# A change to a kernel

A Trainium2 kernel in raw Bass. Each change is traced through the code before it is run; then its result is given, and at the end why.

## The reference

~~~python
import numpy as np
import jax
import jax.numpy as jnp
def _softmax(x, axis=-1):
    return jax.nn.softmax(x, axis=axis)
def _gelu(x):
    return jax.nn.gelu(x, approximate=True)
def _silu(x):
    return jax.nn.silu(x)
def _sigmoid(x):
    return jax.nn.sigmoid(x)
def _layernorm(x, axis=-1, eps=1e-05):
    m = jnp.mean(x, axis=axis, keepdims=True)
    v = jnp.var(x, axis=axis, keepdims=True)
    return (x - m) / jnp.sqrt(v + eps)
def _scatter_add(tgt, idx, src, axis=0):
    return tgt.at[idx].add(src)
def _segment_sum(src, seg, n):
    return jax.ops.segment_sum(src, seg, n)
kernel_name = 'mk_adj_resnorm_d1_adj_r2_49085e'
def setup_inputs(seed: int=0):
    np.random.seed(seed)
    _w = jnp.asarray
    def _rec_inputs():
        import jax
        import jax.numpy as jnp
        _gk = jax.random.key(seed)
        x = -0.0006008 + 1.001 * jax.random.normal(jax.random.fold_in(_gk, 1), (8192, 128), jnp.float32)
        _a = jax.random.bernoulli(jax.random.fold_in(_gk, 2), 0.000976562, (8192, 8192))
        _a = jnp.logical_or(_a, jnp.eye(8192, dtype=bool))
        _af = _a.astype(jnp.float32)
        _af = _af * jax.random.uniform(jax.random.fold_in(_gk, 3), (8192, 8192), jnp.float32, 0.05, 1)
        adj = _af
        return (x, adj)
    x, adj = _rec_inputs()
    def _L0_gnn_setup():
        import jax, jax.numpy as jnp
        import numpy as np
        N = 5000
        F = 128
        key = jax.random.key(seed)
        k1, k2 = jax.random.split(key)
        x = jax.random.normal(k1, (N, F), dtype=jnp.float32)
        A = jax.random.uniform(k2, (N, N), dtype=jnp.float32)
        W = jnp.ones((F,), dtype=jnp.float32)
        return {'input': x, 'A': A, 'W': W}
    _L0_gnn_all = _L0_gnn_setup()
    _L0_gnn_in = {k: v for k, v in _L0_gnn_all.items() if k in ('W',)}
    del _L0_gnn_all
    return {'x': x, 'adj': adj, 'L0_gnn_W': _L0_gnn_in['W']}
def reference(x, adj, L0_gnn_W):
    import jax
    import jax.numpy as jnp
    def _L0_gnn_ref(input, A, W):
        import jax, jax.numpy as jnp
        import numpy as np
        N = 5000
        F = 128
        hidden = input * W
        return A @ hidden
    x = _layernorm(x + _L0_gnn_ref(x, adj, L0_gnn_W), axis=-1)
    return x
_drawn_inputs = setup_inputs
def setup_inputs(seed=0):
    import zlib
    import numpy as np
    out = dict(_drawn_inputs(seed))
    spreads = {'L0_gnn_W': (1.0, 0.2)}
    factors = {}
    for name, (base, spread) in spreads.items():
        noise = np.random.default_rng([zlib.crc32(name.encode()), seed]).standard_normal(out[name].shape)
        drawn = base * np.exp(spread * noise) if base else spread * noise
        out[name] = jnp.asarray(drawn.astype(out[name].dtype))
    for name, factor in factors.items():
        out[name] = (out[name] * factor).astype(out[name].dtype)
    return out
~~~

## The kernel

This version passes the check below.

~~~python
from contextlib import ExitStack
import concourse.bass as bass
from concourse import mybir
F32 = mybir.dt.float32
F32R = mybir.dt.float32r
U16 = mybir.dt.uint16
ALU = mybir.AluOpType
ACT = mybir.ActivationFunctionType
P = 128
ROWS = 512
CHUNKS = 4
EPS = 1e-5
LINE = 2048
RAW = 6
HI = 3
LO = 3
XSEMS = 4
OUT = 2
BANKS = 7
FIRST = 6
QUARTERS = 18
HALVED = 30
FINE = 4
LAG = 3
APART = 10
LAP = 3
WARM = (7, 3)
LAST = 2
ON_PE = 1
COPY_AFTER = 2
PLANES_AFTER = 3
DMA_TURN_AFTER = 4 + RAW
JOIN_AFTER = 11
RESIDUAL_AFTER = 12
SOONER = 2
STATS_AFTER = 13
VARIANCE_AFTER = 14
ROOT_AFTER = 16
NORM_AFTER = 17
ROWS_AFTER = 19
STORE_AFTER = 27
def tile_at(t, tpg):
    if t < FIRST * tpg:
        return t % FIRST, t // FIRST
    return t // tpg, t % tpg
def resnorm_program(nc, x, head, adj, w, ident, xT, out):
    _, TPG, F = x.shape
    F //= CHUNKS
    TILES = QUARTERS + adj.shape[0]
    GROUPS = TILES // TPG
    BLOCKS = ROWS // P
    assert F == P and GROUPS == TPG and CHUNKS * F == ROWS
    assert FINE <= FIRST and QUARTERS % RAW == 0 and HALVED % RAW == 0 and FIRST < BANKS
    PACED = QUARTERS + HALVED
    assert LAG < CHUNKS
    assert (GROUPS - 1 - FIRST) % LAP == 0 and LAP * TPG % HI == 0 and LAP * TPG % LO == 0
    assert FIRST * TPG % HI == 0 and FIRST * TPG % LO == 0 and ON_PE == 1 and FIRST >= BANKS - 1
    def last_tile(g):
        return FIRST * (TPG - 1) + g if g < FIRST else (g + 1) * TPG - 1
    def epilogue_from(g):
        if g == 0:
            return last_tile(FIRST - 1)
        return max(last_tile(g), epilogue_from(g - 1) + APART)
    def by_dma(g):
        return g < GROUPS - ON_PE
    def epilogue_of(t, after):
        return [g for g in range(GROUPS - 1) if epilogue_from(g) + after == t]
    def turned_of(t, after):
        return [g for g in range(GROUPS - 1)
                if epilogue_from(g) + after - (SOONER if g == GROUPS - 2 else 0) == t]
    def parts(n):
        return [slice(i * CHUNKS // n, (i + 1) * CHUNKS // n) for i in range(n)]
    def loads(t):
        return parts(CHUNKS if t < QUARTERS else 2 if t < PACED else 1)
    def pieces(t):
        return parts(CHUNKS if t < FINE else 2 if t < PACED else 1)
    def high_pieces(t):
        return parts(CHUNKS if t < PACED else 1)
    def made(t, i=None):
        done = sum(len(pieces(u)) for u in range(min(t, PACED))) + max(t - PACED, 0)
        return done + (len(pieces(t)) if i is None else i + 1)
    def high_made(t, chunks):
        done = sum(len(high_pieces(u)) for u in range(min(t, PACED))) + max(t - PACED, 0)
        return done + (chunks.stop if t < PACED else 1)
    def whole_high_made(t):
        return t + (PACED * (CHUNKS - 1) + 1)
    def whole_made(t):
        return t + (FINE * CHUNKS + (PACED - FINE) * 2 + 1 - PACED)
    def turn_of(g, b0=0):
        return g - (GROUPS - ON_PE) + (2 if b0 else 1)
    WHOLE = [(g, 0, BLOCKS) for g in range(GROUPS - 1)]
    HALVES = [(GROUPS - 1, 0, BLOCKS // 2), (GROUPS - 1, BLOCKS // 2, BLOCKS)]
    def unit(g, b0):
        return g + (1 if b0 else 0)
    def last_bank(h):
        return (GROUPS + h) % BANKS
    with ExitStack() as ctx:
        def sb(name, shape, dt=F32, align=LINE):
            return ctx.enter_context(nc.sbuf_tensor(name, shape, dt, align_bytes=align))
        def sem(name):
            return ctx.enter_context(nc.semaphore(name))
        x_sb = sb("x_sb", [P, TPG, CHUNKS * F])
        x_hi = sb("x_hi", [P, TPG, CHUNKS * F], F32R)
        x_lo = sb("x_lo", [P, TPG, CHUNKS * F], F32R)
        raw = sb("raw", [P, RAW, CHUNKS, ROWS])
        a_hi = sb("a_hi", [P, HI, CHUNKS, ROWS], F32R)
        a_lo = sb("a_lo", [P, LO, CHUNKS, ROWS], F32R)
        yT = sb("yT", [P, ROWS])
        planes = sb("planes", [P, 2, ROWS], U16)
        turned_planes = sb("turned_planes", [P, 2 * BLOCKS, F], U16)
        z = sb("z", [P, BLOCKS * F])
        o_sb = sb("o_sb", [P, OUT, BLOCKS, F])
        ident_sb = sb("ident_sb", [P, P])
        w_sb = sb("w_sb", [P, 1], align=32)
        stats = sb("stats", [P, BLOCKS, 6], align=32)
        moments = sb("moments", [P, BLOCKS, 2], align=32)
        neg_half = sb("neg_half", [P, BLOCKS], align=32)
        root = sb("root", [P, BLOCKS], align=32)
        rstd0 = sb("rstd0", [P, BLOCKS], align=32)
        newton = sb("newton", [P, BLOCKS], align=32)
        shift = sb("shift", [P, BLOCKS], align=32)
        rstd = sb("rstd", [P, BLOCKS], align=32)
        neg_mean = sb("neg_mean", [P, 1], align=32)
        centred = sb("centred", [P, F], align=32)
        eps = sb("eps", [P, 1], align=32)
        sums = ctx.enter_context(nc.psum_tensor("sums", [P, BANKS, ROWS], F32))
        turned = ctx.enter_context(nc.psum_tensor("turned", [P, BLOCKS * F], F32))
        def last_turned(b):
            return turned if b < BLOCKS // 2 else sums[:, last_bank(b)]
        def z_of(g, b):
            return (z if by_dma(g) else turned if g < GROUPS - 1 else last_turned(b))[:, b * F:(b + 1) * F]
        def halves_of(words):
            return words[:, :].bitcast(U16).rearrange("p (r h) -> p h r", h=2)
        consts_loaded = sem("consts_loaded")
        x_loaded = [sem(f"x_loaded{i}") for i in range(XSEMS)]
        xT_loaded = sem("xT_loaded")
        quarter_loaded = [[sem(f"quarter_loaded{s}_{c}") for c in range(CHUNKS)] for s in range(RAW)]
        half_loaded = [[sem(f"half_loaded{s}_{h}") for h in range(2)] for s in range(RAW)]
        tile_loaded = [sem(f"tile_loaded{s}") for s in range(RAW)]
        first_x_loaded = sem("first_x_loaded")
        zeros_made = sem("zeros_made")
        x_hi_made = sem("x_hi_made")
        x_lo_made = sem("x_lo_made")
        hi_made = sem("hi_made")
        lo_made = sem("lo_made")
        tile_used = sem("tile_used")
        weighed = sem("weighed")
        planes_made = sem("planes_made")
        planes_turned = sem("planes_turned")
        banks_left = sem("banks_left")
        z_joined = sem("z_joined")
        z_made = sem("z_made")
        sums_turned = sem("sums_turned")
        early_turned = sem("early_turned")
        hi_used = sem("hi_used")
        neg_mean_made = sem("neg_mean_made")
        centred_made = sem("centred_made")
        last_row_made = sem("last_row_made")
        eps_made = sem("eps_made")
        half_summed = sem("half_summed")
        half_joined = sem("half_joined")
        stats_made = sem("stats_made")
        moments_made = sem("moments_made")
        neg_half_made = sem("neg_half_made")
        root_made = sem("root_made")
        rstd0_made = sem("rstd0_made")
        newton_made = sem("newton_made")
        rstd_made = sem("rstd_made")
        shift_made = sem("shift_made")
        rows_made = sem("rows_made")
        end_rows_made = sem("end_rows_made")
        rows_stored = [sem(f"rows_stored{i}") for i in range(OUT)]
        CONSTS = 2 * 16
        def out_free(g):
            return rows_stored[g % OUT], 16 * (g // OUT)
        def piece_landed(t, i):
            if t < QUARTERS:
                return quarter_loaded[t % RAW][i], 16 * (t // RAW + 1)
            if t < PACED:
                return half_loaded[t % RAW][i], 16 * ((t - QUARTERS) // RAW + 1)
            return tile_loaded[t % RAW], 16 * ((t - PACED) // RAW + 1)
        def hi_of(t, chunks):
            if t < TILES - 2:
                return a_hi[:, t % HI, chunks]
            return (x_lo if t == TILES - 1 else x_hi)[:, 0:CHUNKS][:, chunks]
        def lo_of(t, chunks):
            if t < TILES - 1:
                return a_lo[:, t % LO, chunks]
            return x_lo[:, CHUNKS:2 * CHUNKS][:, chunks]
        block = ctx.enter_context(nc.Block())
        @block.sync
        def _(sp):
            def load_x(k):
                if k >= XSEMS:
                    sp.wait_ge(x_hi_made, k - XSEMS + 2)
                fs = slice(F if k == 0 else 0, CHUNKS * F)
                sp.dma_start(x_sb[:, k, fs], x[:, k, fs]).then_inc(x_loaded[k % XSEMS], 16)
            def load(t):
                if t >= RAW:
                    sp.wait_ge(lo_made, made(t - RAW))
                for i, cs in enumerate(loads(t)):
                    landed, _ = piece_landed(t, i)
                    if t >= QUARTERS:
                        sp.dma_start(raw[:, t % RAW, cs], adj[t - QUARTERS, :, cs]).then_inc(landed, 16)
                    elif (t, i) != (0, 0):
                        sp.dma_start(raw[:, t % RAW, i], head[t, i]).then_inc(landed, 16)
            def store(g, b0, b1):
                if b0 == 0:
                    sp.wait_ge(rows_made, g * BLOCKS + b1)
                else:
                    sp.wait_ge(end_rows_made, b1 - b0)
                sp.dma_start(out[g, :, b0:b1], o_sb[:, g % OUT, b0:b1]).then_inc(rows_stored[g % OUT], 16)
            def turn(g):
                sp.wait_ge(planes_made, g + 1)
                if g:
                    sp.wait_ge(z_joined, g)
                sp.dma_start_transpose(turned_planes[:, :, :], planes[:, :, :]).then_inc(planes_turned, 16)
            sp.dma_start(x_sb[:, 0, 0:F], x[:, 0, 0:F]).then_inc(first_x_loaded, 16)
            for t in range(TILES):
                g, k = tile_at(t, TPG)
                if t == 0:
                    load_x(0)
                elif (t + 2) % FIRST == 0 and t + 2 < FIRST * TPG:
                    load_x((t + 2) // FIRST)
                load(t)
                if t == 8 * FIRST:
                    sp.dma_start(w_sb[:, :], w).then_inc(consts_loaded, 16)
                    sp.dma_start(ident_sb[:, :], ident).then_inc(consts_loaded, 16)
                if t == TILES - 4 * TPG:
                    sp.wait_ge(x_lo_made, ON_PE)
                    sp.wait_ge(z_made, ON_PE)
                    for i in range(ON_PE):
                        sp.dma_start(x_sb[:, i], xT[i]).then_inc(xT_loaded, 16)
                for done in epilogue_of(t, DMA_TURN_AFTER):
                    turn(done)
                for done in turned_of(t, STORE_AFTER):
                    store(*WHOLE[done])
            for done in range(GROUPS - 1):
                if done not in [g for t in range(TILES) for g in turned_of(t, STORE_AFTER)]:
                    store(*WHOLE[done])
            store(*HALVES[0])
            store(GROUPS - 1, BLOCKS // 2, BLOCKS - 1)
            for g in range(GROUPS - OUT, GROUPS):
                stored, count = out_free(g + OUT)
                sp.wait_ge(stored, count + (2 * 16 if g == GROUPS - 1 else 0))
        @block.scalar
        def _(act):
            LAST_BLOCK = BLOCKS - 1
            def split_x(k):
                fs = slice(F if k == 0 else 0, CHUNKS * F)
                act.wait_ge(x_loaded[k % XSEMS], 16 * (k // XSEMS + 1))
                act.activation(x_hi[:, k, fs], x_sb[:, k, fs], ACT.Copy).then_inc(x_hi_made, 1)
            def split_tile(t):
                if t >= TILES - 2:
                    act.wait_ge(tile_used, (GROUPS - 1) * TPG + 2 * CHUNKS)
                elif t >= HI:
                    act.wait_ge(lo_made, made(t - HI))
                    act.wait_ge(hi_used, t - HI + 1)
                for i, cs in enumerate(high_pieces(t)):
                    landed, count = piece_landed(t, i * len(loads(t)) // len(high_pieces(t)))
                    act.wait_ge(landed, count)
                    act.activation(hi_of(t, cs), raw[:, t % RAW, cs], ACT.Copy).then_inc(hi_made, 1)
                    if (t, i) == (0, 0):
                        split_x(0)
            def copy_sums(g):
                act.wait_ge(tile_used, last_tile(g) + 1)
                if g:
                    act.wait_ge(planes_made, g)
                else:
                    act.wait_ge(consts_loaded, CONSTS)
                act.activation(yT[:, :], sums[:, g % BANKS], ACT.Copy, scale=w_sb[:, 0:1])\
                   .then_inc(banks_left, 1)
            def split_planes(g):
                act.wait_ge(banks_left, g + 2)
                if g:
                    act.wait_ge(planes_turned, 16 * g)
                act.activation(planes[:, :, :], halves_of(yT), ACT.Copy).then_inc(planes_made, 1)
            def join_planes(g):
                act.wait_ge(planes_turned, 16 * (g + 1))
                if g:
                    act.wait_ge(rows_made, BLOCKS * g)
                act.activation(halves_of(z), turned_planes[:, :, :], ACT.Copy).then_inc(z_joined, 1)
            def take_root(g, b0, b1):
                act.wait_ge(moments_made, g * BLOCKS + b1)
                if g and b0 == 0:
                    act.wait_ge(rstd_made, g)
                act.activation(root[:, b0:b1], moments[:, b0:b1, 1], ACT.Sqrt, bias=eps[:, 0:1])\
                   .then_inc(root_made, 1)
            def rows(g):
                act.wait_ge(shift_made, g + 1)
                if g >= OUT:
                    act.wait_ge(*out_free(g))
                for b in range(BLOCKS):
                    act.activation(o_sb[:, g % OUT, b], z_of(g, b), ACT.Identity, bias=shift[:, b:b + 1],
                                   scale=rstd[:, b:b + 1]).then_inc(rows_made, 1)
            def first_rows(g, b0, b1):
                act.wait_ge(shift_made, g + 1)
                act.wait_ge(*out_free(g))
                for b in range(b0, b1):
                    act.activation(o_sb[:, g % OUT, b], z_of(g, b), ACT.Identity, bias=shift[:, b:b + 1],
                                   scale=rstd[:, b:b + 1]).then_inc(rows_made, 1)
            def last_row():
                g, b = GROUPS - 1, LAST_BLOCK
                act.wait_ge(neg_mean_made, 1)
                act.activation(centred[:, :], z_of(g, b), ACT.Identity, bias=neg_mean[:, 0:1]).then_inc(centred_made, 1)
                act.wait_ge(centred_made, 1)
                act.wait_ge(rstd_made, GROUPS + 1)
                act.wait_ge(*out_free(g))
                act.activation(o_sb[:, g % OUT, b], centred[:, :], ACT.Copy, scale=rstd[:, b:b + 1]).then_inc(last_row_made, 1)
                act.wait_ge(last_row_made, 1)
                act.dma_start(out[g, :, b:b + 1], o_sb[:, g % OUT, b:b + 1]).then_inc(rows_stored[g % OUT], 16)
            act.dma_start(raw[:, 0, 0], head[0, 0]).then_inc(quarter_loaded[0][0], 16)
            act.activation(root[0:1, 0:1], nc.const_aps.tensor(1.0, (1, 1), F32), ACT.Sqrt)\
               .then_inc(banks_left, 1)
            act.wait_ge(eps_made, 1)
            act.wait_ge(first_x_loaded, 16)
            act.activation(x_hi[:, 0, 0:F], x_sb[:, 0, 0:F], ACT.Copy).then_inc(x_hi_made, 1)
            for t in range(TILES):
                g, k = tile_at(t, TPG)
                split_tile(t)
                if (t + 2) % FIRST == 0 and t + 2 < FIRST * TPG:
                    split_x((t + 2) // FIRST)
                for done in epilogue_of(t, COPY_AFTER):
                    copy_sums(done)
                for done in epilogue_of(t, PLANES_AFTER):
                    split_planes(done)
                for done in turned_of(t, JOIN_AFTER):
                    join_planes(done)
                for done in turned_of(t, ROOT_AFTER):
                    take_root(*WHOLE[done])
                for done in turned_of(t, ROWS_AFTER):
                    if done < GROUPS - 2:
                        rows(done)
            rows(GROUPS - 2)
            first, second = HALVES
            take_root(*first)
            first_rows(*first)
            take_root(*second)
            last_row()
        @block.gpsimd
        def _(pool):
            for k in range(TPG):
                pool.wait_ge(x_hi_made, k + 2)
                if k == TPG - 1:
                    pool.wait_ge(tile_used, 1)
                pool.tensor_tensor(x_lo[:, k], x_sb[:, k], x_hi[:, k].bitcast(F32), ALU.subtract).then_inc(x_lo_made, 1)
        @block.vector
        def _(vec):
            def split_tile(t):
                if LO <= t < TILES - 1:
                    vec.wait_ge(tile_used, t - LO + 1)
                for i, cs in enumerate(pieces(t)):
                    vec.wait_ge(hi_made, high_made(t, cs))
                    vec.tensor_tensor(lo_of(t, cs), raw[:, t % RAW, cs],
                                      hi_of(t, cs).bitcast(F32), ALU.subtract).then_inc(lo_made, 1)
            def weigh(g):
                vec.wait_ge(tile_used, TILES - LAST)
                vec.wait_ge(xT_loaded, 16 * ON_PE)
                vec.wait_ge(planes_made, g)
                vec.scalar_tensor_tensor(out=yT[:, :], in0=sums[:, g % BANKS], scalar=w_sb[:, 0:1],
                                         in1=x_sb[:, g - (GROUPS - ON_PE)], op0=ALU.mult, op1=ALU.add)\
                   .then_inc(weighed, 1)
            def join(g, b0, b1):
                h = unit(0, b0)
                vec.wait_ge(half_summed, h + 1)
                vec.wait_ge(weighed, ON_PE)
                vec.scalar_tensor_tensor(out=yT[:, b0 * P:b1 * P], in0=sums[:, last_bank(h), b0 * P:b1 * P],
                                         scalar=w_sb[:, 0:1], in1=yT[:, b0 * P:b1 * P],
                                         op0=ALU.mult, op1=ALU.add).then_inc(half_joined, 1)
            def residual(g):
                vec.wait_ge(z_joined, g + 1)
                vec.tensor_tensor(z[:, :], z[:, :], x_sb[:, g], ALU.add).then_inc(z_made, 1)
            def statistics(g, b0, b1):
                for b in range(b0, b1):
                    vec.bn_stats(stats[:, b], z_of(g, b)).then_inc(stats_made, 1)
            def variance(g, b0, b1):
                if g and b0 == 0:
                    vec.wait_ge(shift_made, g)
                for b in range(b0, b1):
                    vec.wait_ge(stats_made, g * BLOCKS + b + 1)
                    vec.bn_aggr(moments[:, b], stats[:, b]).then_inc(moments_made, 1)
                vec.wait_ge(moments_made, g * BLOCKS + b1)
                vec.tensor_scalar(neg_half[:, b0:b1], moments[:, b0:b1, 1], -0.5, -0.5 * EPS,
                                  ALU.mult, ALU.add).then_inc(neg_half_made, 1)
            def mean_of_last():
                vec.tensor_scalar(neg_mean[:, :], moments[:, BLOCKS - 1, 0:1], -1.0, None, ALU.mult)\
                   .then_inc(neg_mean_made, 1)
            def refine(g, b0, b1):
                u = unit(g, b0)
                vec.wait_ge(root_made, u + 1)
                vec.reciprocal(rstd0[:, b0:b1], root[:, b0:b1]).then_inc(rstd0_made, 1)
                vec.wait_ge(rstd0_made, u + 1)
                vec.wait_ge(neg_half_made, u + 1)
                vec.tensor_tensor(newton[:, b0:b1], neg_half[:, b0:b1], rstd0[:, b0:b1], ALU.mult)\
                   .then_inc(newton_made, 1)
                vec.wait_ge(newton_made, 2 * u + 1)
                vec.tensor_tensor(newton[:, b0:b1], newton[:, b0:b1], rstd0[:, b0:b1], ALU.mult)\
                   .then_inc(newton_made, 1)
                vec.wait_ge(newton_made, 2 * u + 2)
                if g and b0 == 0:
                    vec.wait_ge(rows_made, g * BLOCKS)
                vec.scalar_tensor_tensor(out=rstd[:, b0:b1], in0=newton[:, b0:b1], scalar=1.5,
                                         in1=rstd0[:, b0:b1], op0=ALU.add, op1=ALU.mult)\
                   .then_inc(rstd_made, 1)
            def shift_of(g, b0, b1):
                vec.wait_ge(rstd_made, g + 1)
                vec.scalar_tensor_tensor(out=shift[:, b0:b1], in0=moments[:, b0:b1, 0], scalar=-1.0, in1=rstd[:, b0:b1],
                                         op0=ALU.mult, op1=ALU.mult).then_inc(shift_made, 1)
            def end_rows(g, b0, b1):
                vec.wait_ge(rstd_made, unit(g, b0) + 1)
                vec.wait_ge(*out_free(g))
                for b in range(b0, b1):
                    vec.tensor_scalar(o_sb[:, g % OUT, b], z_of(g, b), moments[:, b, 0:1], rstd[:, b:b + 1],
                                      ALU.subtract, ALU.mult).then_inc(end_rows_made, 1)
            vec.memset(x_lo[:, TPG - 1].bitcast(F32), 0.0).then_inc(zeros_made, 1)
            vec.memset(eps[:, :], EPS).then_inc(eps_made, 1)
            for t in range(TILES):
                split_tile(t)
                for done in turned_of(t, RESIDUAL_AFTER):
                    residual(done)
                for done in turned_of(t, STATS_AFTER):
                    vec.wait_ge(z_made, done + 1)
                    statistics(*WHOLE[done])
                for done in turned_of(t, VARIANCE_AFTER):
                    variance(*WHOLE[done])
                for done in turned_of(t, NORM_AFTER):
                    refine(*WHOLE[done])
                    shift_of(*WHOLE[done])
            first, second = HALVES
            weigh(GROUPS - 1)
            join(*first)
            vec.wait_ge(sums_turned, turn_of(*first[:2]))
            statistics(*first)
            variance(*first)
            refine(*first)
            shift_of(*first)
            join(*second)
            vec.wait_ge(early_turned, 1)
            statistics(GROUPS - 1, BLOCKS // 2, BLOCKS - 1)
            vec.wait_ge(sums_turned, turn_of(*second[:2]))
            statistics(GROUPS - 1, BLOCKS - 1, BLOCKS)
            variance(*second)
            mean_of_last()
            refine(*second)
            end_rows(GROUPS - 1, BLOCKS // 2, BLOCKS - 1)
        @block.tensor
        def _(pe):
            def zeros(n):
                for _ in range(n):
                    pe.matmul(sums[:, BANKS - 1], x_lo[:, TPG - 1, 0:P], x_lo[:, TPG - 1], start=True, stop=True)
            def high_chunk(t, c):
                g, k = tile_at(t, TPG)
                if t % FIRST == 0 and c < 2:
                    pe.wait_ge(x_hi_made, c + 1 if t == 0 else k + 2)
                pe.wait_ge(hi_made, high_made(t, slice(c, c + 1)))
                pe.matmul(sums[:, g % BANKS], x_hi[:, k, c * F:(c + 1) * F], hi_of(t, c),
                          start=(k == 0 and c == 0), stop=False)
            def rest_chunk(t, c):
                g, k = tile_at(t, TPG)
                if g == 0 and c == 0:
                    pe.wait_ge(x_lo_made, k + 1)
                mm = pe.matmul(sums[:, g % BANKS], x_lo[:, k, c * F:(c + 1) * F], hi_of(t, c),
                               start=False, stop=False)
                if c == CHUNKS - 1:
                    mm.then_inc(hi_used, 1)
            def low_chunk(t, c):
                g, k = tile_at(t, TPG)
                pe.wait_ge(lo_made, made(t, c * len(pieces(t)) // CHUNKS))
                mm = pe.matmul(sums[:, g % BANKS], x_hi[:, k, c * F:(c + 1) * F], lo_of(t, c),
                               start=False, stop=False)
                if c == CHUNKS - 1:
                    mm.then_inc(tile_used, 1)
            def first_products():
                zeros(WARM[0])
                high_chunk(0, 0)
                low_chunk(0, 0)
                zeros(WARM[1])
                high_chunk(0, 1)
                rest_chunk(0, 0)
                rest_chunk(0, 1)
                for c in range(2, CHUNKS):
                    high_chunk(0, c)
                    rest_chunk(0, c)
            def paced_products(t):
                for c in range(CHUNKS):
                    high_chunk(t, c)
                    rest_chunk(t, c)
                    behind = t * CHUNKS + c - LAG
                    low_chunk(behind // CHUNKS, behind % CHUNKS)
            def products(t, g, k, bank, hi, lo, end):
                if isinstance(g, int) and g == 0:
                    pe.wait_ge(x_hi_made, k + 2)
                    pe.wait_ge(x_lo_made, k + 1)
                pe.wait_ge(hi_made, whole_high_made(t))
                for c in range(CHUNKS):
                    pe.matmul(sums[:, bank], x_hi[:, k, c * F:(c + 1) * F], a_hi[:, hi, c],
                              start=(k == 0 and c == 0), stop=False)
                for c in range(CHUNKS):
                    mm = pe.matmul(sums[:, bank], x_lo[:, k, c * F:(c + 1) * F], a_hi[:, hi, c],
                                   start=False, stop=False)
                mm.then_inc(hi_used, 1)
                pe.wait_ge(lo_made, whole_made(t))
                for c in range(CHUNKS):
                    mm = pe.matmul(sums[:, bank], x_hi[:, k, c * F:(c + 1) * F], a_lo[:, lo, c],
                                   start=False, stop=(end and c == CHUNKS - 1))
                mm.then_inc(tile_used, 1)
            def group(g, after):
                pe.wait_ge(banks_left, g - BANKS + 2)
                for k in range(TPG):
                    s = after * TPG + k
                    products(g * TPG + k, g, k, g % BANKS, s % HI, s % LO, k == TPG - 1)
            def last_products(t, b0, b1, between=None):
                _, k = tile_at(t, TPG)
                rows = slice(b0 * P, b1 * P)
                bank = last_bank(unit(0, b0))
                pe.wait_ge(hi_made, high_made(t, slice(0, CHUNKS)))
                for c in range(CHUNKS):
                    pe.matmul(sums[:, bank, rows], x_hi[:, k, c * F:(c + 1) * F], hi_of(t, c)[:, rows],
                              start=(t == TILES - LAST and c == 0), stop=False)
                for c in range(CHUNKS):
                    pe.matmul(sums[:, bank, rows], x_lo[:, k, c * F:(c + 1) * F], hi_of(t, c)[:, rows],
                              start=False, stop=False)
                if between:
                    turn(*between)
                pe.wait_ge(lo_made, made(t))
                for c in range(CHUNKS):
                    mm = pe.matmul(sums[:, bank, rows], x_hi[:, k, c * F:(c + 1) * F], lo_of(t, c)[:, rows],
                                   start=False, stop=(t == TILES - 1 and c == CHUNKS - 1))
                return mm
            def turn(g, b0, b1):
                pe.wait_ge(half_joined, unit(0, b0) + 1)
                pe.wait_ge(consts_loaded, CONSTS)
                for b in range(b0, b1):
                    mm = pe.transpose(z_of(g, b), yT[:, b * P:(b + 1) * P], ident_sb[:, :])
                    if g == GROUPS - 1 and b0 and b < b1 - 1:
                        mm.then_inc(early_turned, 1)
                mm.then_inc(sums_turned, 1)
            pe.wait_ge(zeros_made, 1)
            first_products()
            for t in range(1, PACED):
                paced_products(t)
            for c in range(CHUNKS - LAG, CHUNKS):
                low_chunk(PACED - 1, c)
            for t in range(PACED, FIRST * TPG):
                g, k = tile_at(t, TPG)
                products(t, g, k, g, t % HI, t % LO, k == TPG - 1)
            with pe.Fori(FIRST, GROUPS - 1, LAP) as g:
                for after in range(LAP):
                    group(g + after, after)
            pe.wait_ge(banks_left, GROUPS - 1 - BANKS + 2)
            for t in range((GROUPS - 1) * TPG, TILES - LAST):
                g, k = tile_at(t, TPG)
                products(t, g, k, g % BANKS, t % HI, t % LO, t == TILES - LAST - 1)
            first, second = HALVES
            for t in range(TILES - LAST, TILES):
                mm = last_products(t, *first[1:])
            mm.then_inc(half_summed, 1)
            for t in range(TILES - LAST, TILES):
                mm = last_products(t, *second[1:], between=first if t == TILES - LAST else None)
            mm.then_inc(half_summed, 1)
            turn(*second)
def kernel(x, adj, L0_gnn_W):
    import numpy as np
    import concourse.bacc as bacc
    from concourse.bass_utils import run_bass_kernel_spmd
    n, f = x.shape
    groups, chunks = n // ROWS, n // P
    tiles = chunks // CHUNKS
    adj_t = np.asarray(adj).reshape(groups, ROWS, tiles, CHUNKS, P).transpose(0, 2, 4, 3, 1)
    order = [tile_at(t, tiles) for t in range(groups * tiles)]
    arrays = {
        "x_l": np.ascontiguousarray(np.asarray(x).reshape(chunks, P, f).transpose(1, 0, 2))
               .reshape(P, tiles, CHUNKS * f),
        "head_l": np.stack([adj_t[g, k].transpose(1, 0, 2) for g, k in order[:QUARTERS]]),
        "adj_l": np.stack([adj_t[g, k] for g, k in order[QUARTERS:]]),
        "w_l": np.asarray(L0_gnn_W).reshape(f, 1),
        "ident_l": np.eye(P, dtype=np.float32),
        "xT_l": np.ascontiguousarray(np.asarray(x).reshape(groups, ROWS, f)[-ON_PE:].transpose(0, 2, 1)),
    }
    nc = bacc.Bacc("TRN2", target_bir_lowering=False, num_devices=1)
    aps = [nc.dram_tensor(name, a.shape, F32, kind="ExternalInput").ap() for name, a in arrays.items()]
    out = nc.dram_tensor("out_l", [groups, P, ROWS // P, f], F32, kind="ExternalOutput").ap()
    resnorm_program(nc, *aps, out)
    r = run_bass_kernel_spmd(nc, [arrays], core_ids=[0])
    return r.results[0]["out_l"].transpose(0, 2, 1, 3).reshape(n, f)
~~~

## The check

Each version is built for the chip and then run in the instruction-level simulator with its race detector on. The run must end, and the outputs must be finite and agree with the reference within bounds. A version can fail by a data race, a semaphore race, a deadlock, NaN or inf, wrong values, a read of memory that it has not written, or a refusal by the build. The simulator fills memory that was never written with NaN and refuses most reads of bytes that still belong to an earlier tile.

## Change 1, to the kernel above

~~~diff
--- before.py
+++ after.py
@@ -16,13 +16,15 @@
 LO = 3
 XSEMS = 4
 OUT = 2
-BANKS = 7
+BANKS = 8
 FIRST = 6
+WIDE = 2
 QUARTERS = 18
 HALVED = 30
 FINE = 4
 LAG = 3
 APART = 10
+LOOP = 9
 LAP = 3
 WARM = (7, 3)
 LAST = 2
@@ -32,16 +34,24 @@
 DMA_TURN_AFTER = 4 + RAW
 JOIN_AFTER = 11
 RESIDUAL_AFTER = 12
-SOONER = 2
+SOONER = 1
 STATS_AFTER = 13
 VARIANCE_AFTER = 14
 ROOT_AFTER = 16
 NORM_AFTER = 17
 ROWS_AFTER = 19
 STORE_AFTER = 27
+def first_of(k):
+    return k * BANKS if k <= WIDE else WIDE * BANKS + (k - WIDE) * FIRST
 def tile_at(t, tpg):
-    if t < FIRST * tpg:
-        return t % FIRST, t // FIRST
+    if t < first_of(WIDE):
+        return t % BANKS, t // BANKS
+    if t < first_of(tpg):
+        t -= first_of(WIDE)
+        return t % FIRST, WIDE + t // FIRST
+    if t < BANKS * tpg:
+        t -= first_of(tpg)
+        return FIRST + t // (tpg - WIDE), WIDE + t % (tpg - WIDE)
     return t // tpg, t % tpg
 def resnorm_program(nc, x, head, adj, w, ident, xT, out):
     _, TPG, F = x.shape
@@ -51,12 +61,14 @@
     BLOCKS = ROWS // P
     assert F == P and GROUPS == TPG and CHUNKS * F == ROWS
     assert FINE <= FIRST and QUARTERS % RAW == 0 and HALVED % RAW == 0 and FIRST < BANKS
+    new_x = [first_of(k) for k in range(TPG)]
     PACED = QUARTERS + HALVED
     assert LAG < CHUNKS
-    assert (GROUPS - 1 - FIRST) % LAP == 0 and LAP * TPG % HI == 0 and LAP * TPG % LO == 0
-    assert FIRST * TPG % HI == 0 and FIRST * TPG % LO == 0 and ON_PE == 1 and FIRST >= BANKS - 1
+    assert (GROUPS - 1 - LOOP) % LAP == 0 and LAP * TPG % HI == 0 and LAP * TPG % LO == 0
+    assert LOOP * TPG % HI == 0 and LOOP * TPG % LO == 0 and ON_PE == 1 and LOOP >= BANKS
+    assert PACED <= first_of(TPG)
     def last_tile(g):
-        return FIRST * (TPG - 1) + g if g < FIRST else (g + 1) * TPG - 1
+        return max(t for t in range(TILES) if tile_at(t, TPG)[0] == g)
     def epilogue_from(g):
         if g == 0:
             return last_tile(FIRST - 1)
@@ -92,6 +104,7 @@
     HALVES = [(GROUPS - 1, 0, BLOCKS // 2), (GROUPS - 1, BLOCKS // 2, BLOCKS)]
     def unit(g, b0):
         return g + (1 if b0 else 0)
+    TURN_BANK = (GROUPS + 2) % BANKS
     def last_bank(h):
         return (GROUPS + h) % BANKS
     with ExitStack() as ctx:
@@ -124,7 +137,7 @@
         centred = sb("centred", [P, F], align=32)
         eps = sb("eps", [P, 1], align=32)
         sums = ctx.enter_context(nc.psum_tensor("sums", [P, BANKS, ROWS], F32))
-        turned = ctx.enter_context(nc.psum_tensor("turned", [P, BLOCKS * F], F32))
+        turned = sums[:, TURN_BANK]
         def last_turned(b):
             return turned if b < BLOCKS // 2 else sums[:, last_bank(b)]
         def z_of(g, b):
@@ -147,7 +160,7 @@
         weighed = sem("weighed")
         planes_made = sem("planes_made")
         planes_turned = sem("planes_turned")
-        banks_left = sem("banks_left")
+        sums_copied = sem("sums_copied")
         z_joined = sem("z_joined")
         z_made = sem("z_made")
         sums_turned = sem("sums_turned")
@@ -220,8 +233,8 @@
                 g, k = tile_at(t, TPG)
                 if t == 0:
                     load_x(0)
-                elif (t + 2) % FIRST == 0 and t + 2 < FIRST * TPG:
-                    load_x((t + 2) // FIRST)
+                elif t + 2 in new_x:
+                    load_x(new_x.index(t + 2))
                 load(t)
                 if t == 8 * FIRST:
                     sp.dma_start(w_sb[:, :], w).then_inc(consts_loaded, 16)
@@ -269,9 +282,9 @@
                 else:
                     act.wait_ge(consts_loaded, CONSTS)
                 act.activation(yT[:, :], sums[:, g % BANKS], ACT.Copy, scale=w_sb[:, 0:1])\
-                   .then_inc(banks_left, 1)
+                   .then_inc(sums_copied, 1)
             def split_planes(g):
-                act.wait_ge(banks_left, g + 2)
+                act.wait_ge(sums_copied, g + 1)
                 if g:
                     act.wait_ge(planes_turned, 16 * g)
                 act.activation(planes[:, :, :], halves_of(yT), ACT.Copy).then_inc(planes_made, 1)
@@ -310,16 +323,15 @@
                 act.wait_ge(last_row_made, 1)
                 act.dma_start(out[g, :, b:b + 1], o_sb[:, g % OUT, b:b + 1]).then_inc(rows_stored[g % OUT], 16)
             act.dma_start(raw[:, 0, 0], head[0, 0]).then_inc(quarter_loaded[0][0], 16)
-            act.activation(root[0:1, 0:1], nc.const_aps.tensor(1.0, (1, 1), F32), ACT.Sqrt)\
-               .then_inc(banks_left, 1)
+            act.activation(root[0:1, 0:1], nc.const_aps.tensor(1.0, (1, 1), F32), ACT.Sqrt)
             act.wait_ge(eps_made, 1)
             act.wait_ge(first_x_loaded, 16)
             act.activation(x_hi[:, 0, 0:F], x_sb[:, 0, 0:F], ACT.Copy).then_inc(x_hi_made, 1)
             for t in range(TILES):
                 g, k = tile_at(t, TPG)
                 split_tile(t)
-                if (t + 2) % FIRST == 0 and t + 2 < FIRST * TPG:
-                    split_x((t + 2) // FIRST)
+                if t + 2 in new_x:
+                    split_x(new_x.index(t + 2))
                 for done in epilogue_of(t, COPY_AFTER):
                     copy_sums(done)
                 for done in epilogue_of(t, PLANES_AFTER):
@@ -450,7 +462,7 @@
                     pe.matmul(sums[:, BANKS - 1], x_lo[:, TPG - 1, 0:P], x_lo[:, TPG - 1], start=True, stop=True)
             def high_chunk(t, c):
                 g, k = tile_at(t, TPG)
-                if t % FIRST == 0 and c < 2:
+                if g == 0 and c < 2:
                     pe.wait_ge(x_hi_made, c + 1 if t == 0 else k + 2)
                 pe.wait_ge(hi_made, high_made(t, slice(c, c + 1)))
                 pe.matmul(sums[:, g % BANKS], x_hi[:, k, c * F:(c + 1) * F], hi_of(t, c),
@@ -504,10 +516,10 @@
                     mm = pe.matmul(sums[:, bank], x_hi[:, k, c * F:(c + 1) * F], a_lo[:, lo, c],
                                    start=False, stop=(end and c == CHUNKS - 1))
                 mm.then_inc(tile_used, 1)
-            def group(g, after):
-                pe.wait_ge(banks_left, g - BANKS + 2)
+            def group(g, like):
+                pe.wait_ge(sums_copied, g - BANKS + 1)
                 for k in range(TPG):
-                    s = after * TPG + k
+                    s = like * TPG + k
                     products(g * TPG + k, g, k, g % BANKS, s % HI, s % LO, k == TPG - 1)
             def last_products(t, b0, b1, between=None):
                 _, k = tile_at(t, TPG)
@@ -541,13 +553,15 @@
                 paced_products(t)
             for c in range(CHUNKS - LAG, CHUNKS):
                 low_chunk(PACED - 1, c)
-            for t in range(PACED, FIRST * TPG):
+            for t in range(PACED, BANKS * TPG):
                 g, k = tile_at(t, TPG)
                 products(t, g, k, g, t % HI, t % LO, k == TPG - 1)
-            with pe.Fori(FIRST, GROUPS - 1, LAP) as g:
+            for g in range(BANKS, LOOP):
+                group(g, g)
+            with pe.Fori(LOOP, GROUPS - 1, LAP) as g:
                 for after in range(LAP):
-                    group(g + after, after)
-            pe.wait_ge(banks_left, GROUPS - 1 - BANKS + 2)
+                    group(g + after, LOOP + after)
+            pe.wait_ge(sums_copied, GROUPS + 3 - BANKS)
             for t in range((GROUPS - 1) * TPG, TILES - LAST):
                 g, k = tile_at(t, TPG)
                 products(t, g, k, g % BANKS, t % HI, t % LO, t == TILES - LAST - 1)
~~~

### Trace

1. The diff, hunk by hunk.
- Constants: BANKS 7→8, new WIDE=2 and LOOP=9, SOONER 2→1.
- `first_of`/`tile_at`: new tile order; it also drives the host packing.
- `new_x`, the asserts, and `last_tile` by search.
- `TURN_BANK = (GROUPS + 2) % BANKS`; `turned` becomes `sums[:, TURN_BANK]`.
- `banks_left` becomes `sums_copied`, and the warm-up Sqrt loses its increment, so thresholds drop by one.
- `load_x`/`split_x` are triggered by `t + 2 in new_x`.
- `high_chunk` waits when `g == 0`.
- `group(g, like)`, the unrolled group 8, the loop from 9, and the final wait `GROUPS + 3 - BANKS`.

2. Sizes. TPG = GROUPS = 16, TILES = 256, PACED = 48. `first_of`: 0, 8, 16, 22, ..., 94, and first_of(16) = 100. Tiles 0..15 give g = t%8, k = 0,1. Tiles 16..99 give g = 0..5, k = 2..15. Tiles 100..113 are g=6 and 114..127 are g=7, both k = 2..15. From 128 on it is t//16. Each (g,k) appears once. Asserts: (15-9)%3 = 0, 144%3 = 0, 9 >= 8, 48 <= 100. All hold.

3. Does x arrive before use? k=1 is loaded and split at t=6, k=2 at t=14, k=15 at t=92. First uses are tiles 8, 16 and 94, each with g=0. `high_chunk` waits `x_hi_made >= k+2`, `rest_chunk` waits `x_lo_made >= k+1`, and `products` waits on both for an integer g of 0. Groups 6 and 7 take k = 2..15 from tile 100, after tile 94 waited for k=15. SP at k=4 (t=26) waits x_hi_made 2, given by `split_x(0)`. No cycle and no unwritten read here.

4. Slots of a_hi and a_lo. Group 8: s = 8*16+k, equal to t. Loop: t = 144+48j+16*after+k against s = 144+16*after+k; 48j is a multiple of 3, so the slots match. Middle trip g=12: t=192, s=144, both 0 mod 3.

5. Start bits and the zero products. The zeros go to bank 7, which group 7 uses at tile 7 with start=True. TensorE matmuls start and complete in order, so that write is safe. All first-eight starts lie in tiles 0..7, which are paced. Pool overwrites x_lo[15] after tile_used 1, which follows the zeros.

6. Bank reuse. `epilogue_from` = 99, 109, ..., 229, 239. copy_sums(0) comes at t=101; group 8 (tile 128) waits for sums_copied 1, group 9 for 2, group 14 for 7 (the copy of group 6, ACT t=161, against tile 224). Group 15 uses bank 7, whose last user is group 7; its wait is 16+3-8 = 11, covering groups 0..10, thus banks 7, 0, 1 and 2. Bank 3 last held group 11. Is its copy ordered before the last transpose? `weigh` waits `planes_made >= 15`, `join` waits weighed, and `turn` waits half_joined, so yes.

7. The lost increment on the warm-up Sqrt. It writes root[0:1,0:1]; the next writer is take_root(0). ScalarE is a strict FIFO, and later ACT increments pass through hi_made, DVE's lo_made and back to ACT before that. `split_planes` waits g+1, exactly the count after copy g. Neither leaves a gap.

8. End schedule with SOONER=1. Group 14: turn on SP at 249 after load(249), join 249, residual 250, stats 251, variance 252, root 254, norm 255, inside the loop. rows(13) comes at 248, before join(14), which waits rows_made 56. store(13) falls at 256 and is caught by the trailing loop before store(14). first_rows needs rows_stored[1] >= 112, the seven stores 1..13. SP reaches store(13) without needing group 15, so there is no deadlock.

9. x_sb[:,0] is replaced at t=192 after z_made 1, whose residual is at 111. x_hi[0:4] is reused after tile_used 248, as the k = 0..7 products end. Both stand ordered.

10. PSUM at the end. `last_bank(0)` = 0, `last_bank(1)` = 1, TURN_BANK = 18%8 = 2. Where do the four transposed blocks go? `return turned if b < BLOCKS // 2 else sums[:, last_bank(b)]`: b=0,1 in bank 2; b=2 in (16+2)%8 = 2, the same bank; b=3 in bank 3. Before, they were a separate tensor for b=0,1 and banks 4 and 5.

11. Who reads bank 2 while PE writes b=2? DVE's statistics(first) come before `join(*second)` on DVE, with moments_made waited for, so half_joined 2 covers them. ACT's `first_rows(*first)` reads z_of(15,0) and z_of(15,1), bank 2 columns 0..255, after `shift_made >= 16` and the store count. PE's `turn(*second)` waits only `half_joined >= 2` and the constants, then transposes into bank 2 columns 256..383. `join(second)` waits half_summed 2 and weighed. Neither requires rows_made from first_rows.

12. Can something indirect order them? half_summed 2 depends on hi_made, lo_made and half_joined 1, all before first_rows. ACT in turn waits for nothing of the second transpose before its reads. shift_made 16 releases ACT while DVE goes straight to join(second), after which PE writes b=2. The two ACT reads and that write fall in the same short stretch. DVE's bn_stats of b=2, after `early_turned`, also reads bank 2 unordered with ACT's reads.

13. Do disjoint columns save it? The Trainium skill's PSUM page says that two engines in one bank and quadrant collide even at disjoint columns, reads against reads included, and must be guarded by bank and quadrant. All 128 partitions are used, so every quadrant is shared. Bytes of b=0,1 are not overwritten, so a detector that counted only bytes would stay silent.

14. Other places: `turned` is a 2-D view, sliced as `sums[:, last_bank(b)]` already was; PSUM is 8 × 2 KiB, exactly full. DVE's end_rows reads b=2 in bank 2 and ACT's last_row reads b=3 in bank 3, separate banks.

15. Weighing. Order, counts, slots and the end schedule hold. The one fault is bank 2 shared by blocks 0, 1 and 2 of the last group, with ACT's reads unordered against PE's write. The forecast is a PSUM bank conflict, reported as a data race; the remaining chance of a pass is that the conflict goes unreported because the bytes are disjoint.

Verdict before the run: it fails with a data race (chance of passing: 30 in 100).

### Result

The version failed with a data race.

~~~text
PsumBankConflict: PSUM bank conflict (core 0): PE WRITE(sums) and the earlier Activation READ(sums) both use PSUM bank 2, partitions 0-31, and nothing orders them: the earlier instruction is Activation instruction #542 and engine PE is only synchronized with Activation instructions through #540.
Prior Instruction I-2369 : ACT Activation out=[dt.float32@o_sb_set+640:[[1024, 128], [1, 128]]] in=[dt.float32@sums_set+1152:[[4096, 128], [1, 128]], dt.float32@shift_set+1:[[4, 128], [1, 1]], dt.float32@rstd_set+1:[[4, 128], [1, 1]], 0] func=ActivationFunctionType.Identity  update:S[rows_made]++1
Current Instruction I-7329 :  PE Matmult wait:S[consts_loaded]>=32 out=[dt.float32@sums_set+1280:[[4096, 128], [1, 128]]] in=[dt.float32@ident_sb_set:[[128, 128], [1, 128]], dt.float32@yT_set+256:[[512, 128], [1, 128]]] start_tensor_calc=True stop_tensor_calc=True is_transpose=True tile_size=(128, 128) tile_position=(0, 0)  update:S[early_turned]++1
~~~

## Trying a fix

Steps 10 to 12 found it: `sums_set+1152` is block 1 in bank 2, read by Activation #542; `sums_set+1280` is PE's transpose of block 2 there. `TURN_BANK` must avoid banks 0 to 3, used by `last_bank`, and bank 7; bank 4 serves, its copy ordered through `weigh`.

~~~diff
--- before.py
+++ after.py
@@ -105,5 +105,5 @@
     def unit(g, b0):
         return g + (1 if b0 else 0)
-    TURN_BANK = (GROUPS + 2) % BANKS
+    TURN_BANK = (GROUPS + 4) % BANKS
     def last_bank(h):
         return (GROUPS + h) % BANKS
~~~

Blocks 0 and 1 now lie in bank 4, block 2 in bank 2 and block 3 in bank 3, so ACT's `first_rows` shares no bank with the second turn. Bank 4 last held group 12; `planes_made >= 15`, `weighed` and `half_joined` order its copy before the first transpose. PSUM space and counts stay unchanged. The remaining risk is a later fault in the closing rows that the first stop hid. Chance of passing: 91 in 100.

The patched version passed the check.

The run confirms that moving `turned` to bank 4 cures the fault; the patched version was not run on a chip. It adds no wait, gives up no part of the change, and keeps ACT's row work free to overlap the second turn. The cause's "must avoid banks 0 to 3" and "bank 7" overstates: only banks 1, 2 and 3 are barred, since `half_joined` 1 already follows DVE's reads of banks 0 and 7. The code shows no other place to mend.

## Why change 1 failed

The rule that decides the case is on the Trainium skill's PSUM page: two engines are kept apart by bank and quadrant, even on disjoint columns. In the older kernel `turned` was a PSUM tensor of its own, with blocks 2 and 3 in banks 4 and 5, so `first_rows` and the second turn needed no wait between them.

By that page a chip is harmed when the accesses overlap: error status, and wrong data for the reader.

The trace in hindsight. Steps 10 to 13 decided it, and they hold. The doubt in steps 13 and 15, whether disjoint columns would go unreported, is settled: for two engines in PSUM the detector counts by bank and partitions, not by bytes. Step 4 slips in a word: the loop from 9 to 15 in steps of 3 has two trips, g=9 and g=12, so g=12 is the last trip and not a middle one; its slots match as the step says. Step 8 says too widely that SP reaches `store(13)` without needing group 15: `load(255)` waits for the low parts of tile 249, and those wait for products of group 15. None of these waits on that group's closing rows, so the step's finding of no deadlock stands. The second conflict in step 12, DVE's `bn_stats` of block 2 against ACT's reads of blocks 0 and 1, follows from the code but was not run to a report; the patched version lacks it, since those blocks lie in bank 4.

To carry over. When a separate PSUM tensor is folded into a rotating bank array, compute every bank index in use at the tail, and check that the accesses of each pair of engines to one bank and quadrant are ordered, even where the columns are disjoint.
